# A change to a kernel

A Trainium2 kernel in Tile for eight cores. Each change is traced through the code before it is run; then its result is given, and at the end why.

## The inputs

From the reference program:

~~~python
kernel_name = 'mk_xattn_ffn_d1_seqx_r2_27e98e'
~~~

The reference program's inputs, by name, type and shape, before any split over the cores:

~~~text
x: bfloat16 [1, 4096, 512]
ctx_1024: bfloat16 [1, 3202, 512]
L0_xattn_Wq: bfloat16 [512, 512]
L0_xattn_bq: bfloat16 [512]
L0_xattn_Wk: bfloat16 [512, 512]
L0_xattn_bk: bfloat16 [512]
L0_xattn_Wv: bfloat16 [512, 512]
L0_xattn_bv: bfloat16 [512]
L0_xattn_Wo: bfloat16 [512, 512]
L0_xattn_bo: bfloat16 [512]
L0_ffn_W_experts: bfloat16 [8, 512, 512]
L0_ffn_b_experts: bfloat16 [8, 512]
L0_ffn_W_router: bfloat16 [8, 512]
L0_ffn_b_router: bfloat16 [8]
~~~

## The kernel

This version passes the check below. Lines that stand in the diff are not repeated here, as marked.

~~~python
import numpy as np
import concourse.bass as bass
from concourse import mybir
BF = mybir.dt.bfloat16
F32 = mybir.dt.float32
AF = mybir.ActivationFunctionType
OP = mybir.AluOpType
PSUM = bass.MemoryType.PSUM
D = 512
NK = 4
H = 16
E = 32
HG = 4
S = 3202
SH = 384
REP = S - 8 * SH
NX = REP - 128
NB = 4
SCALE = 1.0 / float(np.sqrt(E))
EPS = 1e-5
# ... lines 21 to 26 stand in the diff
        "L0_ffn_W_experts": (("core_a", "core_b", "hbm"), None, None),
    }
def _consts():
    ident = np.eye(128, dtype=np.float32)
    m2 = np.zeros((128, HG, H), np.float32)
    for p in range(128):
        for g in range(HG):
            m2[p, g, 4 * g + p // 32] = 1.0
    c1 = np.concatenate([ident, m2.reshape(128, 64)], axis=1)
    vm = np.zeros((32, 512), np.float32)
    for r in range(32):
        vm[r, 32 * (r // 2):32 * (r // 2) + 32] = 1.0
# ... lines 39 to 49 stand in the diff
    ctx = ins["ctx_1024"]
# ... lines 51 to 91 stand in the diff
        nc.sync.dma_start(out=xb[:], in_=x[0].rearrange("(t p) d -> p t d", p=128))
        wo_t = cst.tile([128, NK, D], BF, name="wo_t")
        nc.sync.dma_start(out=wo_t[:], in_=ins["L0_xattn_Wo"].rearrange("(k p) o -> p k o", p=128))
        bo_r = cst.tile([1, D], BF, name="bo_r")
        nc.sync.dma_start(out=bo_r[:], in_=ins["L0_xattn_bo"].rearrange("(a o) -> a o", a=1))
        wr = cst.tile([8, D], BF, name="wr")
        nc.sync.dma_start(out=wr[:], in_=ins["L0_ffn_W_router"][:, :])
        br_r = cst.tile([1, NEXP], BF, name="br_r")
        nc.sync.dma_start(out=br_r[:], in_=ins["L0_ffn_b_router"].rearrange("(a o) -> a o", a=1))
        be_t = cst.tile([8, D], BF, name="be_t")
        nc.sync.dma_start(out=be_t[:], in_=ins["L0_ffn_b_experts"][:, :])
        sel = cst.tile([8, 8, 128], BF, name="sel")
# ... lines 104 to 125 stand in the diff
        kbd = big.tile([128, 2, HG, 32], BF, name="kbd")
        vbd = big.tile([32, 2, D], BF, name="vbd")
        pex = big.tile([32, NB, 128], BF, name="pex")
# ... lines 129 to 241 stand in the diff
                quartets = []
                for b in range(NB):
                    for pair in range(2):
                        for gl in range(2):
                            for q in range(6):
                                quartets.append((b, pair, (gl, q)))
                        if pair == 0:
                            quartets.append((b, None, None))
                units = [(m, i) for m in range(len(quartets)) for i in range(4)]
                groups = [units[k:k + GROUP] for k in range(0, len(units), GROUP)]
                acc = {}
                state = {"g": 0}
                miscq = []
                def later(delay, fn):
# ... lines 256 to 265 stand in the diff
                        return 24, c
                    return 4 * pay[1] + c, 2 * pair + pay[0]
                def emit_extra(hh):
                    t = misc([32, 2, 128])
                    for bb in range(2):
                        for g in range(HG):
                            nc.tensor.matmul(t[:, bb, :], lhsT=kbd[:, hh, g, :], rhs=query(slice(0, 128), 2 * hh + bb, g), start=(bb == 0 and g == 0), stop=(g == HG - 1), skip_group_check=True)
                    nc.scalar.activation(pex[:, 2 * hh:2 * hh + 2, :], t[:], AF.Exp, scale=SCALE)
                def emit_scores(us):
                    s = psr.tile([128, GROUP, 512], F32, name="s", bufs=2)
                    for c in range(4):
                        for j, (m, i) in enumerate(us):
                            rows = slice(32 * i, 32 * i + 32)
                            b = quartets[m][0]
                            kt, g = part(m, c)
                            nc.tensor.matmul(s[:, j, c * 128:(c + 1) * 128], lhsT=KT[rows, b // 2, kt * 128:(kt + 1) * 128], rhs=query(rows, b, g), start=True, stop=True)
                    p = pp.tile([128, GROUP, 512], BF, name="p")
                    k = len(us)
                    nc.scalar.activation(p[:, 0:k, :], s[:, 0:k, :], AF.Exp, scale=SCALE)
                    ph = pp.tile([128, GROUP, 256], BF, name="ph", bufs=6)
                    nc.vector.tensor_tensor(ph[:, 0:k, :], p[:, 0:k, 0:256], p[:, 0:k, 256:512], OP.add)
                    for j, u in enumerate(us):
                        where[u] = (p, ph, j)
                where = {}
                def start_pair(b, pair):
                    a = psr.tile([128, 2, 2, 128], F32, name="acc")
                    acc[(b, pair)] = a
                    for gl in range(2):
                        g = 2 * pair + gl
                        nc.tensor.matmul(a[:, 0, gl, :], lhsT=vbd[:, b // 2, g * 128:(g + 1) * 128], rhs=pex[:, b, :], start=(gl == 0), stop=False, skip_group_check=True)
                        nc.tensor.matmul(a[:, 1, gl, :], lhsT=vmask[:, g * 128:(g + 1) * 128], rhs=pex[:, b, :], start=False, stop=False, skip_group_check=True)
                def emit_pv(m, pair):
                    b = quartets[m][0]
                    a = acc[(b, pair)]
                    whole = quartets[m][1] is None
                    for which in range(2 if whole else 1):
                        for c in (range(2 * pair, 2 * pair + 2) if whole else range(4)):
                            kt, g = part(m, c)
                            for i in range(4):
                                p, _, j = where[(m, i)]
                                nc.tensor.matmul(a[32 * i:32 * i + 32, which, g - 2 * pair, :], lhsT=ones32[:] if which else value(kt, b // 2), rhs=p[:, j, c * 128:(c + 1) * 128], start=False, stop=False, skip_group_check=True)
                def emit_sum(m):
                    b, pair, pay = quartets[m]
                    a = acc[(b, pair)]
                    for c in range(2):
                        for i in range(4):
                            _, ph, j = where[(m, i)]
                            nc.tensor.matmul(a[32 * i:32 * i + 32, 1, pay[0], :], lhsT=ones32[:], rhs=ph[:, j, c * 128:(c + 1) * 128], start=False, stop=(pay == (1, 5) and c == 1), skip_group_check=True)
                attnT = {}
                def finish_pair(b, pair):
                    a = acc.pop((b, pair))
                    if pair == 0:
                        attnT[b] = wk.tile([128, HG, 128], BF, name="attnT")
                    ac = wk.tile([128, 2, 2, 128], F32, name="ac", bufs=1)
                    nc.vector.tensor_copy(ac[:], a[:])
                    rc = wk.tile([128, 2, 128], F32, name="rc", bufs=1)
                    nc.vector.reciprocal(rc[:], ac[:, 1, :, :])
                    nc.vector.tensor_tensor(attnT[b][:, 2 * pair:2 * pair + 2, :], ac[:, 0, :, :], rc[:], OP.mult)
                def ffn_stages(b):
                    st = {}
                    def wo(ks, last):
                        def f():
                            if ks[0] == 0:
                                st["o"] = misc([128, D])
# ... lines 330 to 336 stand in the diff
                                layernorm(x1[:], xn[:])
                                st["x1"], st["xn"] = x1, xn
                        return f
                    def tr():
                        t = misc([128, NK, 128], BF)
                        for k in range(NK):
                            nc.tensor.transpose(t[:, k, :], st["xn"][:, k * 128:(k + 1) * 128], ident)
                        x2 = wk.tile([128, NK, 128], BF, name="x2")
                        nc.vector.tensor_copy(x2[:], t[:])
                        st["x2"] = x2
                    def router():
# ... lines 348 to 354 stand in the diff
                        nc.vector.max(m8[:], lg[:])
                        nm = wk.tile([128, 1], F32, name="nm")
                        nc.vector.tensor_scalar(nm[:], m8[:, 0:1], -1.0, None, OP.mult)
                        st["lg"], st["m8"], st["nm"] = lg, m8, nm
                    def gate():
                        ex = wk.tile([128, NEXP], F32, name="ex")
                        sm = wk.tile([128, 1], F32, name="sm")
                        nc.scalar.activation(ex[:], st["lg"][:], AF.Exp, bias=st["nm"][:], accum_out=sm[:])
                        rsm = wk.tile([128, 1], F32, name="rsm")
                        nc.vector.reciprocal(rsm[:], sm[:])
                        wm = wk.tile([128, NEXP], F32, name="wm")
                        nc.vector.scalar_tensor_tensor(wm[:], st["lg"][:], st["m8"][:, 1:2], ex[:], OP.is_ge, OP.mult)
                        wb = wk.tile([128, NEXP], BF, name="wbb")
                        nc.vector.tensor_scalar(wb[:], wm[:], rsm[:], None, OP.mult)
                        st["w"] = wb
                    def wtr():
                        t = misc([8, 128], BF)
                        nc.tensor.transpose(t[:], st["w"][:], ident)
                        wT = wk.tile([8, 128], BF, name="wT")
                        nc.vector.tensor_copy(wT[:], t[:])
                        st["wT"] = wT
                        st["bc"] = wk.tile([128, NEXP, 128], BF, name="bc", bufs=1)
                        st["xs"] = [None] * NEXP
                    def spread(h):
                        def f():
                            t = misc([128, 4, 128])
                            for e in range(4):
                                nc.tensor.matmul(t[:, e, :], lhsT=sel[:, 4 * h + e, :], rhs=st["wT"][:], start=True, stop=True)
                            nc.vector.tensor_copy(st["bc"][:, 4 * h:4 * h + 4, :], t[:])
                            for e in range(4 * h, 4 * h + 4):
                                xs = cst.tile([128, NK, 128], BF, name=f"xs{e}")
                                nc.vector.tensor_tensor(xs[:], st["x2"][:], st["bc"][:, e, :].unsqueeze(1).to_broadcast([128, NK, 128]), OP.mult)
                                st["xs"][e] = xs
                        return f
                    def moe(e, ks):
                        def f():
                            if e == 0 and ks[0] == 0:
                                st["y"] = misc([128, D])
                                nc.tensor.matmul(st["y"][:], lhsT=st["wT"][:], rhs=be_t[:], start=True, stop=False)
                            for k in ks:
                                nc.tensor.matmul(st["y"][:], lhsT=st["xs"][e][:, k, :], rhs=WA[:, e, k, :], start=False, stop=(e == NEXP - 1 and k == NK - 1))
# ... lines 396 to 402 stand in the diff
                        return f
                    d = 0 if b == NB - 1 else 1
                    later(2 * d, wo([0, 1], False))
                    later(d, wo([2, 3], True))
                    later(4 * d, tr)
                    later(2 * d, router)
                    later(2 * d, gate)
                    later(2 * d, wtr)
                    later(d, spread(0))
                    later(d, spread(1))
                    for e in range(NEXP):
                        later(d if e else 2 * d, moe(e, [0, 1]))
                        later(d, moe(e, [2, 3]))
                def w_tr(k):
                    def f():
                        t = misc([128, NK, 128], BF)
                        for o in range(4):
                            nc.tensor.transpose(t[:, o, :], wraw[:, o, k * 128:(k + 1) * 128], ident)
                        nc.vector.tensor_copy(wt_own[:, k, :], t[:].rearrange("p o c -> p (o c)"))
                        if k == NK - 1:
                            share(WA[:], wt_own[:], 3, repeat="R p k o -> S p R k o")
                    return f
                def wr_tr():
                    t = misc([128, NK, NEXP], BF)
# ... lines 427 to 439 stand in the diff
                    b, pair, pay = quartets[m]
                    ready = (4 * m + 3) // GROUP
                    if pay == (0, 0):
                        if pair == 0:
                            tail.append((-1 if b else ready + 1, 0, lambda b=b: start_pair(b, 0)))
                        else:
                            tail += sums
                            sums = []
                            tail.append((0, 0, lambda b=b: finish_pair(b, 0)))
                            tail.append((-1, 0, lambda b=b: start_pair(b, 1)))
                            tail.append((0, 4, lambda m=m - 1: emit_pv(m, 1)))
                    tail.append((ready + LAG, 4, lambda m=m, pair=pair: emit_pv(m, pair or 0)))
                    if pair is not None:
                        sums.append((ready + LAG + 1, 2, lambda m=m: emit_sum(m)))
                        if len(sums) > 2:
                            tail.append(sums.pop(0))
                    if pay == (1, 5) and pair == 1:
                        tail += sums
                        sums = []
                        tail.append((0, 0, lambda b=b: (finish_pair(b, 1), ffn_stages(b))))
                state["hold"] = -1
                def drain(n):
                    cost = 0
                    while tail and cost < 8 and n > state["hold"]:
                        ready, c, fn = tail[0]
                        if ready > n:
                            return cost
                        if ready == -1 and not state.get("waited"):
                            state["hold"] = n + 1
                            state["waited"] = True
                            return cost
                        state["waited"] = False
                        tail.pop(0)
                        fn()
                        cost += c
                    return cost
# ... lines 476 to 481 stand in the diff
                            miscq.pop(0)[1]()
                n = len(groups)
                while tail:
                    state["g"] = n
                    drain(n)
                    n += 1
                while miscq:
                    miscq.pop(0)[1]()
~~~

## The check

Each version is built for the chip and then run in the instruction-level simulator with its race detector on. The run must end, and the outputs must be finite and agree with the reference within bounds. A version can fail by a data race, a semaphore race, a deadlock, NaN or inf, wrong values, a read of memory that it has not written, or a refusal by the build. The simulator fills memory that was never written with NaN and refuses most reads of bytes that still belong to an earlier tile. Tile gives a tile its slot at its first write; tiles of one tag take their slots in the order in which the code first writes them, while other ready work may be reordered; a deadlock over slots is found when the kernel is built. The race detector takes semaphore waits and drains, with what follows from them, as order. Queue order serves between TensorE's matmuls and transposes, except in the row-tile case below; on another engine it does not order a compute instruction's write after an earlier compute instruction's read, whatever the distance. It also counts as data races, when nothing orders them, two engines on one PSUM bank and 32-partition quadrant, reads included; two matmuls from different row tiles of one tiling mode into one bank and quadrant; and two Pool instructions in which different Q7 cores both read or both write the same 16 partitions, the cores being counted from each operand's start partition. A wait on an engine's compute instruction covers its earlier compute instructions. Most reads of SBUF or PSUM bytes last written under another tensor's name are refused, padding included.

## Change 1, to the kernel above

~~~diff
--- before.py
+++ after.py
@@ -21,6 +21,7 @@
 NEXP = 8
 GROUP = 3
 LAG = 2
+WARM = 8
 def input_shard_spec():
     return {
         "x": (None, ("core_a", "core_b", "hbm"), None),
@@ -39,11 +40,11 @@
     sel = np.zeros((8, 8, 128), np.float32)
     for e in range(8):
         sel[e, e, :] = 1.0
-    rep = np.zeros((64, 2, 128), np.float32)
+    rep = np.zeros((64, 128), np.float32)
     for p in range(64):
         for i in range(4):
-            rep[p, p // 32, 32 * i + p % 32] = 1.0
-    return c1, vm, sel.reshape(8, 1024), rep.reshape(64, 256)
+            rep[p, 32 * i + p % 32] = 1.0
+    return c1, vm, sel.reshape(8, 1024), rep
 def kernel(tc, ins, outs):
     nc = tc.nc
     x = ins["x"]
@@ -51,41 +52,39 @@
     out = outs[0]
     ET = mybir.EngineType
     c1_np, vm_np, sel_np, rep_np = _consts()
-    pid = nc.sync.partition_id()
     with tc.tile_pool(name="cst", bufs=1) as cst, \
             tc.tile_pool(name="big", bufs=1) as big, \
             tc.tile_pool(name="pp", bufs=8) as pp, \
             tc.tile_pool(name="wk", bufs=2) as wk:
+        xq = big.tile([128, 4, D], BF, name="xq")
+        xv = x[0].rearrange("(r g i) d -> g r (i d)", g=4, i=4)
+        for g in range(4):
+            (nc.sync if g % 2 else nc.scalar).dma_start(out=xq[32 * g:32 * g + 32].rearrange("p i d -> p (i d)"), in_=xv[g])
+        c1f = cst.tile([128, 192], BF, name="c1f")
+        nc.gpsimd.dma_start(out=c1f[:], in_=nc.inline_tensor(c1_np, name="c1tab")[:])
+        ident = c1f[:, 0:128]
+        pid = nc.sync.partition_id()
         xo = big.tile([128, 4, D], BF, name="xo")
         nc.sync.dma_start(out=xo[:, 0:3, :], in_=ctx[0, bass.ds(pid * SH, SH), :].rearrange("(t p) d -> p t d", p=128))
         wk_t = cst.tile([128, NK, D], BF, name="wk_t")
         nc.scalar.dma_start(out=wk_t[:], in_=ins["L0_xattn_Wk"].rearrange("(k p) o -> p k o", p=128))
-        c1f = cst.tile([128, 192], BF, name="c1f")
-        nc.gpsimd.dma_start(out=c1f[:], in_=nc.inline_tensor(c1_np, name="c1tab")[:])
-        ident = c1f[:, 0:128]
-        xq = big.tile([128, 4, D], BF, name="xq")
-        xv = x[0].rearrange("(r g i) d -> i g r d", g=4, i=4)
-        for i in range(4):
-            for g in range(4):
-                nc.sync.dma_start(out=xq[32 * g:32 * g + 32, i, :], in_=xv[i, g])
-        nc.scalar.dma_start(out=xo[:, 3, :], in_=ctx[0, 8 * SH:8 * SH + 128, :])
+        nc.sync.dma_start(out=xo[:, 3, :], in_=ctx[0, 8 * SH:8 * SH + 128, :])
         xe = big.tile([NX, D], BF, name="xe")
-        nc.scalar.dma_start(out=xe[:], in_=ctx[0, 8 * SH + 128:S, :])
+        nc.sync.dma_start(out=xe[:], in_=ctx[0, 8 * SH + 128:S, :])
+        bk_r = cst.tile([1, D], BF, name="bk_r")
+        nc.gpsimd.dma_start(out=bk_r[:], in_=ins["L0_xattn_bk"].rearrange("(a o) -> a o", a=1))
+        bq16 = cst.tile([16, 4, E], BF, name="bq16")
+        nc.gpsimd.dma_start(out=bq16[:], in_=ins["L0_xattn_bq"].rearrange("(h a e) -> h a e", a=1, e=E).to_broadcast([16, 4, E]))
         wq_t = cst.tile([128, NK, D], BF, name="wq_t")
         nc.scalar.dma_start(out=wq_t[:], in_=ins["L0_xattn_Wq"].rearrange("(k p) o -> p k o", p=128))
-        bk4 = cst.tile([4, 128], BF, name="bk4")
-        nc.gpsimd.dma_start(out=bk4[:], in_=ins["L0_xattn_bk"].rearrange("(g p) -> g p", p=128))
-        bq16 = cst.tile([16, 4, E], BF, name="bq16")
-        for i in range(4):
-            nc.gpsimd.dma_start(out=bq16[:, i, :], in_=ins["L0_xattn_bq"].rearrange("(h e) -> h e", e=E))
+        rept = cst.tile([64, 128], BF, name="rept")
+        nc.gpsimd.dma_start(out=rept[:], in_=nc.inline_tensor(rep_np, name="reptab")[:])
         wv_t = cst.tile([128, NK, D], BF, name="wv_t")
-        nc.scalar.dma_start(out=wv_t[:], in_=ins["L0_xattn_Wv"].rearrange("(k p) o -> p k o", p=128))
+        nc.sync.dma_start(out=wv_t[:], in_=ins["L0_xattn_Wv"].rearrange("(k p) o -> p k o", p=128))
         bvb = cst.tile([128, D], BF, name="bvb")
         nc.gpsimd.dma_start(out=bvb[:], in_=ins["L0_xattn_bv"].rearrange("(a o) -> a o", a=1).to_broadcast([128, D]))
         vmask = cst.tile([32, D], BF, name="vmask")
         nc.gpsimd.dma_start(out=vmask[:], in_=nc.inline_tensor(vm_np, name="vmtab")[:])
-        rept = cst.tile([64, 2, 128], BF, name="rept")
-        nc.gpsimd.dma_start(out=rept[:].rearrange("p a b -> p (a b)"), in_=nc.inline_tensor(rep_np, name="reptab")[:])
         wraw = big.tile([128, NK, D], BF, name="wraw")
         nc.sync.dma_start(out=wraw[:], in_=ins["L0_ffn_W_experts"][0].rearrange("(t p) i -> p t i", p=128))
         xb = big.tile([128, NB, D], BF, name="xb")
@@ -104,22 +103,24 @@
         nc.gpsimd.dma_start(out=sel[:].rearrange("e a b -> e (a b)"), in_=nc.inline_tensor(sel_np, name="seltab")[:])
         ones32 = cst.tile([128, 32], BF, name="ones32")
         nc.vector.memset(ones32[:], 1.0)
-        ones_r = cst.tile([1, 128], BF, name="ones_r")
-        nc.vector.memset(ones_r[:], 1.0)
+        ones_w = cst.tile([1, SH], BF, name="ones_w")
+        nc.vector.memset(ones_w[:], 1.0)
+        ones_r = ones_w[:, 0:128]
         neghalf = cst.tile([128, 1], F32, name="neghalf")
         nc.vector.memset(neghalf[:], -0.5)
         zw = cst.tile([128, 512], BF, name="zw")
         nc.vector.memset(zw[:], 0.0)
         KR = big.tile([64, 8, SH + REP], BF, name="KR")
-        VA = big.tile([128, 8, 5, 64], BF, name="VA")
-        QR = big.tile([128, 8, 2, 4, 32], BF, name="QR")
+        VA = [big.tile([128, 8, 5, E], BF, name=f"VA{h}") for h in range(2)]
+        QR = [big.tile([128, 8, 4, 32], BF, name=f"QR{h}") for h in range(2)]
         WA = big.tile([128, 8, NK, D], BF, name="WA")
         YA = [nc.dram_tensor(f"ya{b}", [8, 128, D], BF) for b in range(NB - 1)]
         YA.append(big.tile([128, 8, D], BF, name="YA3"))
         k_own = big.tile([64, 8, SH + REP], BF, name="k_own")
-        v_own = big.tile([128, 5, D], BF, name="v_own")
-        nc.vector.memset(v_own[:, 4, :], 0.0)
-        q_own = big.tile([128, H, 128], BF, name="q_own")
+        v_own = [big.tile([128, 5, 8 * E], BF, name=f"v_own{h}") for h in range(2)]
+        for h in range(2):
+            nc.vector.memset(v_own[h][:, 4, :], 0.0)
+        q_own = [big.tile([128, 8, 128], BF, name=f"q_own{h}") for h in range(2)]
         wt_own = big.tile([128, NK, D], BF, name="wt_own")
         cT = big.tile([128, NK, SH + REP], BF, name="cT")
         KT = big.tile([128, 2, 25 * 128], BF, name="KT")
@@ -129,113 +130,127 @@
         cex = big.tile([128, NK, 32], BF, name="cex")
         xT = big.tile([128, NK, 4, 128], BF, name="xT")
         wrT = cst.tile([128, NK, NEXP], BF, name="wrT")
-        bkf = cst.tile([128, 4], F32, name="bkf")
         bqf = cst.tile([128, H], F32, name="bqf")
         def layernorm(src, dst):
             st = wk.tile([128, 6], F32, name="st")
             nc.vector.bn_stats(st[:], src)
             mv = wk.tile([128, 2], F32, name="mv")
             nc.vector.bn_aggr(mv[:], st[:])
+            rs = wk.tile([128, 1], F32, name="rs")
             ve = wk.tile([128, 1], F32, name="ve")
             nc.vector.tensor_scalar(ve[:], mv[:, 1:2], EPS, None, OP.add)
-            rs = wk.tile([128, 1], F32, name="rs")
             nc.gpsimd.tensor_tensor(rs[:], ve[:], neghalf[:], OP.pow)
             nc.vector.tensor_scalar(dst, src, mv[:, 0:1], rs[:], OP.subtract, OP.mult)
         with tc.collective(
             replica_groups=[list(range(8))],
-            shared_outs=[KR[:], VA[:], QR[:], WA[:]] + [y[:] for y in YA],
-            sems=4 + NB,
+            shared_outs=[KR[:], VA[0][:], VA[1][:], QR[0][:], QR[1][:], WA[:]] + [y[:] for y in YA],
+            sems=7 + NB,
         ) as cc, tc.manual_schedule(engines={ET.PE, ET.Activation}):
             def share(dst, src, sem, **pat):
                 inc = cc.remote_dma_broadcast_einops(dst, src, remote_sem=cc.sems[sem], **pat)
                 cc.wait_inc(cc.sems[sem], inc, acquire=[dst])
-            with tc.tile_pool(name="ps0", bufs=8, space=PSUM) as ps0:
+            def copy(eng, dst, src):
+                if eng == 0:
+                    nc.scalar.activation(dst, src, AF.Copy)
+                else:
+                    nc.vector.tensor_copy(dst, src)
+            def k_matmuls(hh, kp, s, lo, n):
+                for k in range(NK + 1):
+                    for u in range(4):
+                        col = (4 * s + u) * 64 + hh * E
+                        nc.tensor.matmul(
+                            kp[32 * u:32 * u + 32, :],
+                            lhsT=wk_t[:, k, col:col + E] if k < NK else bk_r[:, col:col + E],
+                            rhs=cT[:, k, lo:lo + n] if k < NK else ones_w[:, 0:n], start=(k == 0), stop=(k == NK))
+            def q_heads(hh, c0, n, alloc):
+                qp = alloc([128, n, 128])
+                for c in range(c0, c0 + n):
+                    h = 2 * c + hh
+                    for k in range(NK):
+                        for i in range(4):
+                            nc.tensor.matmul(qp[32 * i:32 * i + 32, c - c0, :], lhsT=wq_t[:, k, h * E:(h + 1) * E], rhs=xT[:, k, i, :], start=(k == 0), stop=(k == NK - 1))
+                bias = bqf[:].rearrange("p (c h) -> p h c", h=2)[:, hh, c0:c0 + n]
+                nc.vector.tensor_tensor(q_own[hh][:, c0:c0 + n, :], qp[:], bias.unsqueeze(2).to_broadcast([128, n, 128]), OP.add)
+            def v_tile(hh, t, alloc):
+                rows = 128 if t < 4 else 32
+                vp = alloc([rows, 8 * E])
+                for k in range(NK):
+                    nc.tensor.matmul(
+                        vp[:].rearrange("p (c e) -> p c e", e=E),
+                        lhsT=cT[:, k, t * 128:(t + 1) * 128] if t < 4 else cex[:, k, :],
+                        rhs=wv_t[:, k, :].rearrange("p (c h e) -> p h c e", h=2, e=E)[:, hh], start=(k == 0), stop=(k == NK - 1))
+                nc.vector.tensor_tensor(
+                    v_own[hh][0:rows, t, :].rearrange("p (c e) -> p c e", e=E), vp[:].rearrange("p (c e) -> p c e", e=E),
+                    bvb[0:rows, :].rearrange("p (c h e) -> p h c e", h=2, e=E)[:, hh], OP.add)
+            def share_k(hh):
+                share(KR[32 * hh:32 * hh + 32], k_own[32 * hh:32 * hh + 32], 4 * hh, rearrange="R p S f -> S p R f")
+            def share_q(hh):
+                share(QR[hh][:].rearrange("p r g q -> p r (g q)"), q_own[hh][:], 4 * hh + 1, rearrange="R p S f -> S p R f")
+            def share_v(hh):
+                share(VA[hh][:], v_own[hh][:], 4 * hh + 2, rearrange="R p t (S f) -> S p R t f")
+            def replicate(hh, r, alloc, eng):
+                n = SH if r < 8 else REP
+                part = slice(32 * hh, 32 * hh + 32)
+                src = KR[part, r, 0:SH] if r < 8 else KR[part, 0, SH:SH + REP]
+                kp = alloc([128, n])
+                nc.tensor.matmul(kp[:], lhsT=rept[part, :], rhs=src, start=True, stop=True)
+                m = min(n, SH) if r < 8 else 128
+                copy(eng, KT[:, hh, r * SH:r * SH + m], kp[:, 0:m])
+                if r == 8:
+                    kex = wk.tile([128, NX], BF, name="kex")
+                    nc.vector.tensor_copy(kex[:], kp[:, 128:REP])
+                    nc.vector.tensor_tensor(
+                        kbd[:, hh].rearrange("p g (h j) -> p g h j", j=NX),
+                        kex[:].unsqueeze(1).unsqueeze(1).to_broadcast([128, HG, H, NX]),
+                        c1f[:, 128:192].rearrange("p (g h) -> p g h", g=HG).unsqueeze(3).to_broadcast([128, HG, H, NX]),
+                        OP.mult)
+            def spread_v(hh):
+                nc.vector.tensor_tensor(
+                    vbd[:, hh].rearrange("p (j d) -> p j d", d=E),
+                    VA[hh][0:32, 0, 4, :].unsqueeze(1).to_broadcast([32, H, E]),
+                    vmask[:].rearrange("p (j d) -> p j d", d=E), OP.mult)
+            with tc.tile_pool(name="ps0", bufs=4, space=PSUM) as ps0:
+                def alloc0(shape, dt=F32):
+                    return ps0.tile(shape, dt, name="ps")
                 scr = wk.tile([128, 1], F32, name="scr")
                 nc.scalar.activation(scr[:], neghalf[:], AF.Exp)
-                wps = ps0.tile([128, 512], F32, name="ps")
-                for i in range(8):
+                wps = alloc0([128, 512])
+                for i in range(WARM):
                     nc.tensor.matmul(wps[:], lhsT=zw[:, 0:128], rhs=zw[:], start=True, stop=True)
-                def transpose_rows(src, rows, col, dst):
-                    tp = ps0.tile([128, NK, 128], BF, name="ps")
+                def transpose_rows(src, rows, dst, eng):
+                    tp = alloc0([128, NK, 128], BF)
                     for k in range(NK):
                         nc.tensor.transpose(tp[:, k, 0:rows], src[:, k * 128:(k + 1) * 128], ident[0:rows, 0:rows])
-                    nc.vector.tensor_copy(dst[:, :, col:col + rows], tp[:, :, 0:rows])
-                for t in range(3):
-                    transpose_rows(xo[:, t, :], 128, t * 128, cT)
-                transpose_rows(xo[:, 3, :], 128, SH, cT)
-                transpose_rows(xe[:], NX, SH + 128, cT)
-                tp = ps0.tile([128, 4], BF, name="ps")
-                nc.tensor.transpose(tp[:], bk4[:], ident[0:4, 0:4])
-                nc.vector.tensor_copy(bkf[:], tp[:])
-                for s in range(4):
-                    for lo, n in ((0, SH), (SH, REP)):
-                        kp = ps0.tile([128, n], F32, name="ps")
-                        for k in range(NK):
-                            for u in range(2):
-                                nc.tensor.matmul(kp[64 * u:64 * u + 64, :], lhsT=wk_t[:, k, (2 * s + u) * 64:(2 * s + u + 1) * 64], rhs=cT[:, k, lo:lo + n], start=(k == 0), stop=(k == NK - 1))
-                        for u in range(2):
-                            rows = slice(64 * u, 64 * u + 64)
-                            if u == 0:
-                                nc.scalar.activation(k_own[:, 2 * s + u, lo:lo + n], kp[rows, :], AF.Identity, bias=bkf[rows, s:s + 1])
-                            else:
-                                nc.vector.tensor_scalar(k_own[:, 2 * s + u, lo:lo + n], kp[rows, :], bkf[rows, s:s + 1], None, OP.add)
-                share(KR[:], k_own[:], 0, rearrange="R p S f -> S p R f")
+                    copy(eng, dst, tp[:, :, 0:rows])
+                for t in range(4):
+                    transpose_rows(xo[:, t, :], 128, cT[:, :, t * 128:(t + 1) * 128], t % 2)
+                transpose_rows(xe[:], NX, cT[:, :, SH + 128:SH + REP], 0)
                 for i in range(4):
-                    xh = wk.tile([128, D], BF, name="xh")
-                    layernorm(xq[:, i, :], xh[:])
-                    tp = ps0.tile([128, NK, 128], BF, name="ps")
-                    for k in range(NK):
-                        nc.tensor.transpose(tp[:, k, :], xh[:, k * 128:(k + 1) * 128], ident)
-                    nc.vector.tensor_copy(xT[:, :, i, :], tp[:])
-                tp = ps0.tile([128, H], F32, name="ps")
+                    layernorm(xq[:, i, :], xq[:, i, :])
+                kpa = ps0.tile([128, 2, 512], F32, name="kpa", bufs=1)
+                kpb = ps0.tile([128, 2, 512], F32, name="kpb", bufs=1)
+                for lo, n, kp in ((0, SH, kpa), (SH, REP, kpb)):
+                    for s in range(2):
+                        k_matmuls(0, kp[:, s, 0:n], s, lo, n)
+                    for u in range(4):
+                        copy(int(u == 3 if n == SH else u > 0), k_own[0:32, :, lo:lo + n].rearrange("p (s u) f -> p u s f", u=4)[:, u], kp[32 * u:32 * u + 32, :, 0:n])
+                share_k(0)
+                tp = alloc0([128, H])
                 nc.tensor.matmul(tp[:], lhsT=bq16[:].rearrange("h i e -> h (i e)"), rhs=ident[0:16, 0:16], start=True, stop=True)
                 nc.vector.tensor_copy(bqf[:], tp[:])
-                for h4 in range(4):
-                    qp = ps0.tile([128, 4, 128], F32, name="ps")
-                    for hh in range(4):
-                        h = 4 * h4 + hh
-                        for k in range(NK):
-                            for i in range(4):
-                                nc.tensor.matmul(qp[32 * i:32 * i + 32, hh, :], lhsT=wq_t[:, k, h * E:(h + 1) * E], rhs=xT[:, k, i, :], start=(k == 0), stop=(k == NK - 1))
-                    nc.vector.tensor_tensor(q_own[:, 4 * h4:4 * h4 + 4, :], qp[:], bqf[:, 4 * h4:4 * h4 + 4].unsqueeze(2).to_broadcast([128, 4, 128]), OP.add)
-                share(QR[:].rearrange("p r h g q -> p r h (g q)"), q_own[:], 1, rearrange="R p (S h) f -> S p R h f")
-                for t in range(4):
-                    vp = ps0.tile([128, D], F32, name="ps")
-                    for k in range(NK):
-                        nc.tensor.matmul(vp[:], lhsT=cT[:, k, t * 128:(t + 1) * 128], rhs=wv_t[:, k, :], start=(k == 0), stop=(k == NK - 1))
-                    nc.vector.tensor_tensor(v_own[:, t, :], vp[:], bvb[:], OP.add)
+                for i in range(4):
+                    transpose_rows(xq[:, i, :], 128, xT[:, :, i, :], i % 2)
+                q_heads(0, 0, 4, alloc0)
+                q_heads(0, 4, 4, alloc0)
+                share_q(0)
                 nc.vector.tensor_copy(
                     cex[:].rearrange("p k (h j) -> p k h j", j=NX),
                     cT[:, :, SH + 128:SH + REP].unsqueeze(2).to_broadcast([128, NK, H, NX]))
-                vp = ps0.tile([32, D], F32, name="ps")
-                for k in range(NK):
-                    nc.tensor.matmul(vp[:], lhsT=cex[:, k, :], rhs=wv_t[:, k, :], start=(k == 0), stop=(k == NK - 1))
-                nc.vector.tensor_tensor(v_own[0:32, 4, :], vp[:], bvb[0:32, :], OP.add)
-                share(VA[:], v_own[:], 2, rearrange="R p t (S f) -> S p R t f")
-                def replicate(hh, r, alloc, eng):
-                    n = SH if r < 8 else REP
-                    src = KR[:, r, 0:SH] if r < 8 else KR[:, 0, SH:SH + REP]
-                    kp = alloc([128, n])
-                    nc.tensor.matmul(kp[:], lhsT=rept[:, hh, :], rhs=src, start=True, stop=True)
-                    m = min(n, SH) if r < 8 else 128
-                    if eng == 0:
-                        nc.scalar.activation(KT[:, hh, r * SH:r * SH + m], kp[:, 0:m], AF.Copy)
-                    else:
-                        nc.vector.tensor_copy(KT[:, hh, r * SH:r * SH + m], kp[:, 0:m])
-                    if r == 8:
-                        kex = wk.tile([128, NX], BF, name="kex")
-                        nc.vector.tensor_copy(kex[:], kp[:, 128:REP])
-                        nc.vector.tensor_tensor(
-                            kbd[:, hh].rearrange("p g (h j) -> p g h j", j=NX),
-                            kex[:].unsqueeze(1).unsqueeze(1).to_broadcast([128, HG, H, NX]),
-                            c1f[:, 128:192].rearrange("p (g h) -> p g h", g=HG).unsqueeze(3).to_broadcast([128, HG, H, NX]),
-                            OP.mult)
-                        nc.vector.tensor_tensor(
-                            vbd[:, hh].rearrange("p (j d) -> p j d", d=E),
-                            VA[0:32, 0, 4, hh * E:(hh + 1) * E].unsqueeze(1).to_broadcast([32, H, E]),
-                            vmask[:].rearrange("p (j d) -> p j d", d=E), OP.mult)
-                for n, r in enumerate([8, 0, 1, 2, 3, 4, 5, 6, 7]):
-                    replicate(0, r, lambda sh: ps0.tile(sh, F32, name="ps"), 1 if r == 8 else n % 2)
+                for t in range(5):
+                    v_tile(0, t, alloc0)
+                share_v(0)
+                for n, r in enumerate([0, 1, 8, 2, 3, 4, 5, 6, 7]):
+                    replicate(0, r, alloc0, n % 2)
             with tc.tile_pool(name="psr", bufs=1, space=PSUM, reuse_waits="tile") as psr:
                 def misc(shape, dt=F32):
                     return psr.tile(shape, dt, name="misc")
@@ -256,10 +271,10 @@
                     base = miscq[-1][0] if miscq else state["g"]
                     miscq.append((max(base, state["g"]) + delay, fn))
                 def query(rows, b, g):
-                    return QR[rows, 4 * (b % 2):4 * (b % 2) + 4, b // 2, g, :]
+                    return QR[b // 2][rows, 4 * (b % 2):4 * (b % 2) + 4, g, :]
                 def value(kt, hh):
                     r, t = (kt // 3, kt % 3) if kt < 24 else (0, 3)
-                    return VA[:, r, t, hh * E:(hh + 1) * E]
+                    return VA[hh][:, r, t, :]
                 def part(m, c):
                     b, pair, pay = quartets[m]
                     if pair is None:
@@ -330,7 +345,7 @@
                             for k in ks:
                                 nc.tensor.matmul(st["o"][:], lhsT=attnT[b][:, k, :], rhs=wo_t[:, k, :], start=(k == 0), stop=False)
                             if last:
-                                nc.tensor.matmul(st["o"][:], lhsT=ones_r[:], rhs=bo_r[:], start=False, stop=True)
+                                nc.tensor.matmul(st["o"][:], lhsT=ones_r, rhs=bo_r[:], start=False, stop=True)
                                 x1 = wk.tile([128, D], F32, name="x1")
                                 nc.vector.tensor_tensor(x1[:], st["o"][:], xb[:, b, :], OP.add)
                                 xn = wk.tile([128, D], BF, name="xn")
@@ -348,7 +363,7 @@
                         t = misc([128, NEXP])
                         for k in range(NK):
                             nc.tensor.matmul(t[:], lhsT=st["x2"][:, k, :], rhs=wrT[:, k, :], start=(k == 0), stop=False)
-                        nc.tensor.matmul(t[:], lhsT=ones_r[:], rhs=br_r[:], start=False, stop=True)
+                        nc.tensor.matmul(t[:], lhsT=ones_r, rhs=br_r[:], start=False, stop=True)
                         lg = wk.tile([128, NEXP], F32, name="lg")
                         nc.vector.tensor_copy(lg[:], t[:])
                         m8 = wk.tile([128, 8], F32, name="m8")
@@ -396,7 +411,7 @@
                             if e == NEXP - 1 and ks[-1] == NK - 1:
                                 yb = wk.tile([128, D], BF, name="yb")
                                 nc.vector.tensor_tensor(yb[:], st["y"][:], st["x1"][:], OP.add)
-                                share(YA[b][:], yb[:], 4 + b, repeat="R p f -> S p R f" if b == NB - 1 else "R p f -> S R p f")
+                                share(YA[b][:], yb[:], 7 + b, repeat="R p f -> S p R f" if b == NB - 1 else "R p f -> S R p f")
                                 nc.sync.dma_start(
                                     out=out[0].rearrange("(r t p) d -> t p r d" if b == NB - 1 else "(r t p) d -> t r p d", r=8, p=128)[b],
                                     in_=YA[b][:])
@@ -427,13 +442,35 @@
                     for k in range(NK):
                         nc.tensor.transpose(t[:, k, :], wr[:, k * 128:(k + 1) * 128], ident[0:8, 0:8])
                     nc.vector.tensor_copy(wrT[:], t[:])
-                emit_extra(0)
                 for k in range(NK):
                     later(1, w_tr(k))
                 later(1, wr_tr)
-                for r in range(9):
-                    later(2, lambda r=r: replicate(1, r, misc, 1))
-                later(2, lambda: emit_extra(1))
+                def k_late(s, lo, n):
+                    kp = misc([128, n])
+                    k_matmuls(1, kp[:], s, lo, n)
+                    for u in range(4):
+                        copy(1, k_own[32:64, 4 * s + u, lo:lo + n], kp[32 * u:32 * u + 32, :])
+                    if (s, lo) == (1, SH):
+                        share_k(1)
+                def q_late(c):
+                    q_heads(1, c, 2, misc)
+                    if c == 6:
+                        share_q(1)
+                def v_late(t):
+                    v_tile(1, t, misc)
+                    if t == 4:
+                        share_v(1)
+                for s in range(2):
+                    later(1, lambda s=s: k_late(s, 0, SH))
+                for s in range(2):
+                    later(1, lambda s=s: k_late(s, SH, REP))
+                for c in range(0, 8, 2):
+                    later(1, lambda c=c: q_late(c))
+                for t in range(5):
+                    later(1, lambda t=t: v_late(t))
+                for n, r in enumerate([8, 0, 1, 2, 3, 4, 5, 6, 7]):
+                    later(2 if n == 0 else 1, lambda r=r: replicate(1, r, misc, 1))
+                later(1, lambda: (spread_v(1), emit_extra(1)))
                 tail = []
                 sums = []
                 for m in range(len(quartets)):
@@ -476,6 +513,9 @@
                 for n, us in enumerate(groups):
                     state["g"] = n
                     emit_scores(us)
+                    if n == 0:
+                        spread_v(0)
+                        emit_extra(0)
                     cost = drain(n)
                     for _ in range(2 if cost == 0 else 1 if cost <= 6 else 0):
                         if miscq and miscq[0][0] <= n:
~~~

### Trace

1. The diff in order.
   - `WARM = 8` replaces the literal 8.
   - `rep` becomes [64,128].
   - Loads are reordered. `xq` takes four DMAs, `bk4` becomes `bk_r` [1,512], and `bq16` takes one broadcast DMA.
   - `ones_w` [1,384] holds `ones_r`. `VA`, `QR`, `v_own` and `q_own` split by `hh`. `bkf` goes.
   - `shared_outs` is widened and `sems=7 + NB`.
   - Helpers for K, Q, V and spread are added. `ps0` becomes 4 `ps` slots plus `kpa` and `kpb`. Layernorm runs in place.
   - `query` and `value` are re-indexed, and the `YA` semaphores become `7 + b`.
   - The second half (`hh`=1) moves into `miscq`. `spread_v(0)` and `emit_extra(0)` run at n == 0.

2. Does the new `xq` load permute rows? The old view put x row 16r+4g+i at partition 32g+r, slot i. The new `"(r g i) d -> g r (i d)"` with g=4, i=4, r=32 sends `xv[g]` to partitions 32g..32g+31 with (i d) contiguous. The placement is the same. `bq16` reads [16,1,32] broadcast to [16,4,32], a repeated source only. `bqf` is therefore unchanged.

3. PSUM room. `ps` tiles reach at most [128,512] F32 = 2 KiB, one bank, so 4 banks. `kpa` and `kpb` are [128,2,512] F32, two banks each. The total is 8 of 8. In `psr`, `s` takes 2×3, `acc` 1, `misc` 1, again 8. SBUF: splitting keeps sums equal (for example `QR` 4096 = 2×2048 bytes), `xh` (2 KiB) goes, and `ones_w` and `bk_r` add about 1.3 KiB. Space does not grow.

4. K matmuls, hh=0. For s=0, u=0 the column is 0; for s=1, u=3 it is 7·64=448, head 14 = 2·7+0. Output goes to quadrant u of bank s. k=0 has `start`; each start clears only its own bank and quadrant, as the Trainium skill says of the zero region on its PSUM page, so interleaving four u is safe. The fifth pass has K=1: `bk_r[:, col:col+E]` [1,32] against `ones_w[:, 0:n]` [1,n], n=384 or 130, both written (DMA, memset). Is it a different row tile of one mode in one bank? The first four are 128-row tiles; the last uses row position 0 alone in its smaller mode, so no mode has two row tiles there.

5. Evacuation. `"p (s u) f -> p u s f"` at u gives slots u and 4+u, matching `kp[32u:32u+32, :, 0:n]` with s as the middle dimension. ACT and DVE read the same banks but different quadrants. For n=384, u=0..2 go to ACT and 3 to DVE; for 130, u=0 to ACT and the rest to DVE. All 8 slots × 514 columns of `k_own[0:32]` are written before `share_k(0)`.

6. Semaphores. hh=0 uses 0, 1, 2; `WA` uses 3; hh=1 uses 4, 5, 6; `YA` uses 7..10. 7+4=11 covers index 10. Each index has one `share` call, so no wait meets another share's increments. `KR[0:32]` and `KR[32:64]` are disjoint destinations and sources, so a late remote write to the second half cannot touch reads of the first.

7. In-place layernorm. `bn_stats` reads `xq[:, i, :]`, then the last `tensor_scalar` writes it. Could the write pass the earlier read? The write needs `rs` from GpSimd, which needs `ve`, which needs `bn_aggr`, which needs `bn_stats`. Those are data dependencies with waits. Source and destination coincide exactly rather than shifting, so the two-port overlap is not met. The transposes that follow read the normalised BF values, the same precision as `xh`.

8. Q and V layouts. `q_heads` writes `q_own[hh][:, c]` for head 2c+hh, bias from `"p (c h) -> p h c"`. Sharing gives `QR[hh]` [128, r, g·q], and `query` indexes half b//2, as before. A later c restarts the same bank and quadrants only after the earlier c has stopped, so cleared bits lose no sum. `v_tile` takes `wv_t` columns (c h e) at hh, eight blocks of 32; `"R p t (S f)"` with 256/8=32 fills `VA[hh]` [128,8,5,32]. Tile 4 has rows 0..31 written over a whole-tile memset, so no unwritten row is sent. Two-SBUF-input ops such as `spread_v` start both inputs at partition 0.

9. `replicate`. `rept[part]` and `KR[part]` both start at 32·hh, K=32. `rep[p, 32*i + p % 32]` gives each half the identity copied four times. KT columns: r=7 ends at 3072, r=8 fills 3072:3200 and sends two columns to `kex`. For hh=1 the row tile is 1, but a `misc` tile gets only that matmul, and the DVE evacuation separates it from the next tenant. The `s` tiles reuse `ps0` banks only after the ACT or DVE copies release them.

10. Is the second half traced before its first reader? Quartets per b: 12+1+12 = 25, so b=2 starts at quartet 50, unit 200, group 66. `miscq` entries become due at 1..5 (weights), 6..9 (`k_late`), 10..13 (`q_late`), 14..18 (`v_late`), 20..28 (replicate) and 29 (`spread_v`, `emit_extra`), 28 entries. A group with one `emit_pv` (4) and one `emit_sum` (2) costs 6 and pops one; idle groups pop two; catch-up groups at cost 8 or 10 pop none. Those cluster after pair boundaries, a handful before group 66. About 38 groups are spare, and `ffn_stages(0)` queues behind these entries. `start_pair(2,0)` comes later still.

11. Order inside the queue: the `k_late` calls are (0,0), (1,0), (0,384), (1,384), and the share fires on the last, with all of `k_own[32:64]` written. `q_late` shares at c=6, and `v_late` at t=4 with `cex` already made. `start_pair(0,0)` follows `spread_v(0)` and `emit_extra(0)` at n=0, so `vbd[:, 0]` and `pex[:, 0:2]` exist.

12. Deadlock? PE runs in written order and `misc` has one slot. Each new stage allocates, fills and evacuates before the next, and the held `y` and `o` tiles belong to consecutive entries of the same FIFO. The PE wait in `replicate(1, 8)` needs every core's semaphore 4 share, which depends only on earlier work. No cycle forms.

13. Weighing. No certain fault appears. The riskiest access is the read of `KT[:, 1]` and `QR[1]` by group 66; the FIFO due times ending at 29 close it. Residual doubt is in the broadcast helper with a 32-partition source, whose body is not printed. The forecast is a pass.

Verdict before the run: it passes the check (chance of passing: 82 in 100).

### Result

The version passed the check.

## Why change 1 passed

A near version failed with a semaphore race:

~~~text
concourse.bass_interp.WorkerRaceCondition: Worker process crashed during simulation: 1 (exit code 1), 2 (exit code 1), 3 (exit code 1), 4 (exit code 1), 5 (exit code 1), 6 (exit code 1), 7 (exit code 1), 8 (exit code 1)
[cut]
~~~

From that version to this one:

~~~diff
--- before.py
+++ after.py
@@ -412,5 +412,5 @@
                                 yb = wk.tile([128, D], BF, name="yb")
                                 nc.vector.tensor_tensor(yb[:], st["y"][:], st["x1"][:], OP.add)
-                                share(YA[b][:], yb[:], 4 + b, repeat="R p f -> S p R f" if b == NB - 1 else "R p f -> S R p f")
+                                share(YA[b][:], yb[:], 7 + b, repeat="R p f -> S p R f" if b == NB - 1 else "R p f -> S R p f")
                                 nc.sync.dma_start(
                                     out=out[0].rearrange("(r t p) d -> t p r d" if b == NB - 1 else "(r t p) d -> t r p d", r=8, p=128)[b],
~~~

The easiest place to break is the numbering of the collective's slots. The second half adds `share_k(1)`, `share_q(1)` and `share_v(1)` on `4 * hh` to `4 * hh + 2`, that is 4, 5 and 6. `WA` keeps 3. The old FFN line used `4 + b`, which is 4 to 7 for the four batches. The version that passes writes `7 + b`, so `YA` takes 7 to 10 inside `sems=7 + NB` = 11, and every slot serves one `share`.

The near version differs only in `4 + b`. There `YA[0]`, `YA[1]` and `YA[2]` share slots 4, 5 and 6 with the late K, Q and V. A push adds 2 from each sender to every receiver's slot, and `cc.wait_inc` only declares the count. A peer's `YA` increment can therefore land before another peer's late K increment, and the wait of K's readers can be met by it. The rule is the tool fact that a remote increment which a wait did not count is reported when it is ordered neither after that wait nor after the increments that the wait counted. The failure was a semaphore race; the printed part of its message names a race condition in the crashed workers and no slot. The repair changes only the slots of `YA`, and 4, 5 and 6 are the only slots that the near version uses twice, so the race lies on one or more of these three.

On a chip. No chip run of this version is shown, and a pass in the simulator leaves that open.

The trace in hindsight. The forecast was right. Step 6 decided it: 0, 1, 2 for the first half, 3 for `WA`, 4, 5, 6 for the second half, 7 to 10 for `YA`, eleven slots in all, one `share` each.

Recounted: 28 queue entries with the last due at 29, 25 quartets per batch, unit 200 in group 66, 8 PSUM banks in either pool.

Step 10 estimates "a handful" of groups that pop nothing rather than counting them. Step 13 leaves open the broadcast helper with a 32-partition source, whose body is not printed; the run settles that for the simulator only.

To carry over. When a change splits one broadcast into several with new semaphore slots, list the slot of every `share` call, the old ones included, and check that no slot serves two broadcasts whose remote increments nothing orders and that the highest index fits `sems`.
